# A change to a kernel

A Trainium2 kernel in raw Bass. Each change is traced through the code before it is run; then its result is given, and at the end why.

## The inputs

From the reference program:

~~~python
kernel_name = 'mk_sandwich_d1_jaxref_r8_a1d1c3'
~~~

The reference program's inputs, by name, type and shape:

~~~text
L0_attn_x: float32 [16, 512, 128]
L0_attn_Wq: float32 [128, 128]
L0_attn_bq: float32 [128]
L0_attn_Wk: float32 [128, 32]
L0_attn_bk: float32 [32]
L0_attn_Wv: float32 [128, 32]
L0_attn_bv: float32 [32]
L0_attn_Wo: float32 [128, 128]
L0_attn_bo: float32 [128]
L0_ffn_wqkv: float32 [2, 128, 1536]
L0_ffn_q_scale: float32 [2, 64]
L0_ffn_k_scale: float32 [2, 64]
L0_ffn_wo: float32 [2, 512, 128]
L0_ffn_ln_g: float32 [2, 128]
L0_ffn_ln_b: float32 [2, 128]
L0_ffn_w1: float32 [2, 128, 682]
L0_ffn_b1: float32 [2, 682]
L0_ffn_w2: float32 [2, 341, 128]
L0_ffn_b2: float32 [2, 128]
~~~

## The kernel

This version passes the check below. Parts that the changes do not touch are left out, as marked.

~~~python
from contextlib import ExitStack
import numpy as np
import concourse.bass as bass
from concourse import mybir
F32 = mybir.dt.float32
F32R = mybir.dt.float32r
BF16 = mybir.dt.bfloat16
I32 = mybir.dt.int32
ALU = mybir.AluOpType
ACT = mybir.ActivationFunctionType
AX = mybir.AxisListType.X
P = 128
B, T, D = 16, 512, 128
TT = T // P
EPS = 1e-5
MASKED = -1e30
# ... lines 17 to 22 left out
ROWS = P // G1
# ... lines 24 to 45 left out
    def __init__(self, parts):
        self.parts = parts
        self.base, self.k = 0, 0
    def body(self, b):
        p1, p2, p3 = self.parts
        self.base = p1 if isinstance(b, int) and b == 0 else b * (p1 + p2 + p3) + (p1 - p3)
        self.k = 0
    def epilogue(self):
        p1, p2, p3 = self.parts
        self.base, self.k = B * (p1 + p2 + p3) - p3, 0
# ... lines 56 to 64 left out
    def one(b, slot, first=False, last=False):
        for t in tallies:
            t.body(b)
        body(b, slot, first, last)
        for t in tallies:
            t.check(sum(t.parts) - (t.parts[2] if first else 0) - (t.parts[0] if last else 0))
    one(0, 0, first=True)
# ... lines 72 to 78 left out
def sandwich_kernel(nc, x, Wq, bq, Wk, bk, Wv, bv, Wo, bo, wqkv, q_scale, k_scale, wo, ln_g, ln_b, w1, b1, w2, b2,
# ... lines 80 to 82 left out
    with ExitStack() as whole:
        def sem(name):
            return whole.enter_context(nc.semaphore(name))
        def resident(name, shape, dt=F32):
            return whole.enter_context(nc.sbuf_tensor(name, shape, dt))
        ident = resident("ident", [P, P])
        ident_bf = resident("ident_bf", [P, P], BF16)
# ... lines 90 to 103 left out
    for instruction in rsqrt_steps(dve, y, v, t):
        step(instruction())
def causal_attention(nc, sem, ident, ident_bf, x1_v, u, x_v, Wq, bq, Wk, bk, Wv, bv, Wo, bo, cos1, sin1):
    with ExitStack() as ctx:
        def sb(name, shape, dt=F32):
            return ctx.enter_context(nc.sbuf_tensor("a_" + name, shape, dt))
        def banks(name, n):
            return ctx.enter_context(nc.psum_tensor("a_" + name, [P, n, 512], F32))
# ... lines 112 to 127 left out
        qT = sb("qT", [P, 2, J1, T], F32R)
        qmT = sb("qmT", [P, 2, T], F32R)
        kT = sb("kT", [P, 2, G1, T], F32R)
        v = sb("v", [P, 2, TT, G1, ROWS])
        probs = sb("probs", [P, 2, NU, 512])
        oT = sb("oT", [P, 2, T])
        rden = sb("rden", [P, TT, G1])
# ... lines 135 to 141 left out
        s_bank = banks("s", 2)
        st_bank = banks("st", 3)
        o_bank = banks("o", 1)[:, 0]
# ... lines 145 to 152 left out
        LOADS, CONSTS_MADE = 10, 13
# ... lines 154 to 158 left out
            def task(name, *args):
                if name in tasks:
                    tasks[name](*args)
# ... lines 162 to 214 left out
        nothing = lambda *a: None
# ... lines 216 to 307 left out
            def step(instruction, stats=False):
                n = steps.next()
                if not isinstance(n, int) or n > 0:
                    dve.wait_ge(dve_step, n)
                    if stats:
                        dve.memset(pause[:], 0.0)
                instruction().then_inc(dve_step, 1)
# ... lines 315 to 324 left out
            def normed(dst, src, which, whole=None):
                for t in range(TT):
                    last = dve.tensor_scalar(dst(t), src(t), mv_2[:, which, t, 0:1], rstd_2[:, which, t:t + 1], ALU.subtract, ALU.mult)
                    if whole and not t:
                        last.then_inc(whole, 1)
                return last
# ... lines 331 to 359 left out
            def scores(b, slot, j, c):
                i, gs = CHUNKS[c]
                n = (b * J1 + j) * NCH + c
                dve.wait_ge(scores_filled, n + 1)
                w = (i + 1) * P
                dve.tensor_reduce(qpack[:, slot, i, j, gs[0]:gs[-1] + 1, NEG_MAX],
                                  s_bank[:, (j * NCH + c) % 2, 0:w * len(gs)].rearrange("p (g s) -> p g s", g=len(gs)),
                                  AX, ALU.max, negate=True).then_inc(maxed, 1)
# ... lines 368 to 399 left out
        def _(pe):
# ... lines 401 to 434 left out
            def max_turn(b, slot, j):
                pe.wait_ge(maxed, (b * J1 + j + 1) * NCH)
                act_turn(lambda t: qpack[:, slot, t, j, :, :].rearrange("p g r -> p (g r)"))
# ... lines 438 to 475 left out
            def o_turn(b, slot, j):
                pe.wait_ge(o_copied, b * J1 + j + 1)
                n = for_dve.next()
                pe.wait_ge(dve_bank_copied, n)
                for t in range(TT):
                    last = pe.transpose(dve_bank[:, t * P:(t + 1) * P], oT[:, j % 2, t * P:(t + 1) * P], ident[:])
                last.then_inc(dve_bank_filled, 1)
                steps.next()
# ... lines 484 to 502 left out
            program(pe, [for_act, for_dve, steps], scores, units, dict(
                norm=norm, x_turn=x_turn, project=project, k_turn=k_turn, q_turn=q_turn, max_turn=max_turn, pv=pv,
                o_turn=o_turn, attn_turn=attn_turn, out_project=out_project, last_norms=last_norms, u_turn=u_turn))
DEPTH, HEADS, DH, WIN = 2, 8, 64, 64
INNER = HEADS * DH
PAIRS = HEADS // 2
HID = int(D * 4 * 2 / 3)
HC = -(-HID // P)
HREST = HID - (HC - 1) * P
SPAN = P + WIN
QK_SCALE = 8.0
def xpos_tables():
    half = np.arange(0, DH, 2, dtype=np.float32)
# ... lines 516 to 518 left out
    base = ((half + 0.4 * DH) / (1.4 * DH)).astype(np.float64)
    scale = base[None, :] ** (((t - T // 2) / float(WIN // 2)).astype(np.float64)[:, None])
    two = lambda a, sign=1.0: np.concatenate([sign * a, a], axis=1)
    q_by, k_by = scale * QK_SCALE, 1.0 / scale
# ... lines 523 to 550 stand in the diff
    @property
    def at(self):
        return {c: self.base[c] + self.k[c] for c in COUNTED}
    def task(self, name, l, b, slot, *args):
        if name == "project":
            self.projected[args] = self.at
        if name in self.tasks:
            self.tasks[name](l, b, slot, *args, at=self.projected[args] if name == "sums" else self.at)
# ... lines 559 to 567 stand in the diff
            if isinstance(b, int):
                self.k[c] += b * whole
            else:
# ... lines 571 to 581 stand in the diff
        begins = before and isinstance(here[1], int) and here[1] == 0
        for s in range(STEPS2):
            if ends and s == 0:
# ... lines 585 to 617 stand in the diff
            self.layer(l)
            self.body((l, B - 1), 1, (l, B - 2), (l + 1, 0))
            self.body((l + 1, 0), 0, (l, B - 1), (l + 1, 1))
        l = DEPTH - 1
# ... lines 622 to 632 stand in the diff
        def sb(name, shape, dt=F32):
            return ctx.enter_context(nc.sbuf_tensor("b_" + name, shape, dt))
        def banks(name, n):
            return ctx.enter_context(nc.psum_tensor("b_" + name, [P, n, 512], F32))
        w_high = sb("w_high", [D, 3 * INNER], F32R)
        w_low = sb("w_low", [D, 3 * INNER], F32R)
# ... lines 639 to 670 stand in the diff
        stats, mv, pause = sb("stats", [P, TT, 6]), sb("mv", [P, TT, 2]), sb("pause", [P, 1])
        var, rstd, tmp4 = (sb(n, [P, TT]) for n in ("var", "rstd", "tmp4"))
        hid = sb("hid", [P, HC, T])
# ... lines 674 to 710 stand in the diff
            def load(sem, count, loads):
                assert len(loads) == count
                for dst, src in loads:
                    sp.dma_start(dst, src).then_inc(sem, 16)
            def load_attn(l, b, slot, at):
# ... lines 716 to 718 left out
                load(attn_loaded, ATTN_LOADS, [
                    (tab, tab2), (w_raw, one(Wqkv, l).rearrange("a p n -> (a p) n")),
                    (scales[:, 0, :], one(q_scale, l).to_broadcast([P, DH])),
                    (scales[:, 1, :], one(k_scale, l).to_broadcast([P, DH]))])
# ... lines 723 to 729 stand in the diff
                    loads += [(w1[:, half, 0:HID], one(W1, l)[:, :, half * HID:(half + 1) * HID].rearrange("a p n -> (a p) n")),
                              (b1r[:, half, 0:HID], one(B1, l)[:, half * HID:(half + 1) * HID])]
                load(ffn_loaded, FFN_LOADS, loads)
            def load_products(l, b, slot, at):
                if at_start(l, b):
                    sp.wait_ge(w2_zeroed, 1)
                else:
                    sp.wait_ge(x_freed, at["x"])
                load(products_loaded, PRODUCT_LOADS, [
# ... lines 739 to 770 stand in the diff
                pool.wait_ge(w1_freed, at["w1"] + 1)
                if not at_start(l, b) or i > 0:
                    pool.wait_ge(c_made, n)
# ... lines 774 to 781 left out
                                                  table(x, lo), ALU.mult)
                last.then_inc(pool_step, 1)
# ... lines 784 to 790 stand in the diff
            def weights_attn(l, b, slot, at):
                act.wait_ge(attn_loaded, (l + 1) * ATTN_LOADS * 16)
                act.copy(w_high[:], w_raw).then_inc(split_made, 1)
            def weights_ffn(l, b, slot, at):
# ... lines 795 to 798 left out
            def h(l, b, slot, at):
                act.copy(h_high[LOW, :], ds_u(b, LOW, slice(0, T))).then_inc(high_made, 1)
                act.copy(h_high[UP, 1:T], ds_u(b, UP, slice(0, T - 1))).then_inc(high_made, 1)
# ... lines 802 to 808 stand in the diff
                    act.wait_ge(ss_made, n)
                if not at_start(l, b) or i >= 2:
                    act.wait_ge(a_made, n - 1)
                    act.wait_ge(c_made, n - 1)
                act.activation(sq[:], w_banks[:], ACT.Square).then_inc(squared, 1)
# ... lines 814 to 844 stand in the diff
                act.copy(h2[UP, 1:T], x2[UP, 0:T - 1]).then_inc(h2_made, 1)
            def gates(l, b, slot, at):
                for c, (name, bank) in enumerate(work_banks):
# ... lines 848 to 859 stand in the diff
                    self.n = at["dve"]
                def __call__(self, instruction):
# ... lines 862 to 864 left out
            def weights_attn(l, b, slot, at):
# ... lines 866 to 877 left out
            def weights_ffn(l, b, slot, at):
                step = Steps(at)
# ... lines 880 to 902 left out
            def rs_(l, b, slot, at):
                step = Steps(at)
# ... lines 905 to 907 left out
            def scale(l, b, slot, i, at):
                n = seq(l, b) * TT + i
                dve.wait_ge(c_made, n + 1)
# ... lines 911 to 942 stand in the diff
            def stat(l, b, slot, at):
                step = Steps(at)
# ... lines 945 to 955 left out
            def rstd_(l, b, slot, at):
# ... lines 957 to 959 left out
            def values(l, b, slot, at):
                for c, (name, bank) in enumerate(work_banks):
                    dve.wait_ge(filled[name], at[name] + 1)
                    r = slice(0, P if c < HC - 1 else HREST)
                    dve.scalar_tensor_tensor(hid[r, c, :], bank[r, :], bias[r, c:c + 1], hid[r, c, :], ALU.add,
                                             ALU.mult).then_inc(freed[name], 1)
            def down(l, b, slot, at):
# ... lines 967 to 978 stand in the diff
                if not at_start(l, b):
                    for name in freed:
                        pe.wait_ge(freed[name], at[name])
                for half in range(2):
                    for c in range(HC):
                        r = P if c < HC - 1 else HREST
# ... lines 985 to 991 stand in the diff
            def project(l, b, slot, i, at):
                if i == 0:
                    pe.wait_ge(low_made, seq(l, b) + 1)
# ... lines 995 to 1070 stand in the diff
                last.then_inc(x_filled, 1)
            def stat(l, b, slot, at):
                pe.wait_ge(h2_made, seq(l, b) + 1)
# ... lines 1074 to 1077 left out
            def rstd_(l, b, slot, at):
# ... lines 1079 to 1088 left out
            def gates(l, b, slot, at):
                pe.wait_ge(x_freed, at["x"])
                up(1, at)
            def values(l, b, slot, at):
                up(0, at)
            def down(l, b, slot, at):
                pe.wait_ge(x_freed, at["x"])
# ... lines 1096 to 1103 stand in the diff
        sb = lambda name, shape: ctx.enter_context(nc.sbuf_tensor("c_" + name, shape, F32))
        groups, tiles = B // GROUP, GROUP * TT
        uf = sb("uf", [D, 2, GROUP, T])
# ... lines 1107 to 1111 left out
        rstd, shift = (sb(n, [P, 2, tiles]) for n in ("rstd", "shift"))
        pause = sb("pause", [P, 1])
        bank = ctx.enter_context(nc.psum_tensor("c_bank", [P, 2, GROUP, TT * D], F32))
        copied, turned, dve_step, normed, made = (sem("c_" + n) for n in "copied turned dve_step normed made".split())
# ... lines 1116 to 1132 left out
            def one(g, slot, first, last):
                if not last:
                    load(g + 1, 1 - slot)
                sp.wait_ge(made, g + 1)
                sp.dma_start(of_group(out_v, g), y[:, slot].rearrange("p s (i d) -> p s i d", i=TT)).then_inc(stored[slot], 16)
# ... lines 1138 to 1143 left out
            def copy(g, slot):
                if not early(g):
                    act.wait_ge(turned, g - 1)
                act.copy(uf[:, slot], of_group(u, g)).then_inc(copied, 1)
# ... lines 1148 to 1162 left out
            def one(g, slot, first, last):
                pool.wait_ge(loaded[slot], (g - slot) * 8 + 16)
                pool.wait_ge(normed, g + 1)
                pool.tensor_tensor(y[:, slot], y[:, slot], x1[:, slot], ALU.add).then_inc(made, 1)
# ... lines 1167 to 1169 left out
            def one(g, slot, first, last):
                pe.wait_ge(copied, g + 1)
                if not early(g):
                    pe.wait_ge(normed, g - 1)
                for n in range(tiles):
                    t = slice(n % TT * P, (n % TT + 1) * P)
                    last_one = pe.transpose(bank[:, slot, n // TT, t], uf[:, slot, n // TT, t], ident[:])
                last_one.then_inc(turned, 1)
# ... lines 1178 to 1182 left out
                def step(instruction):
                    instruction.then_inc(dve_step, 1)
                    count[0] = count[0] + 1
                    dve.wait_ge(dve_step, count[0])
# ... lines 1187 to 1201 left out
def kernel(**inputs):
# ... lines 1203 to 1210 left out
    args = [nc.dram_tensor(n, a.shape, _mybir.dt.from_np(a.dtype), kind="ExternalInput").ap() for n, a in arrays.items()]
    args.append(nc.dram_tensor("out_0", (B, T, D), _mybir.dt.float32, kind="ExternalOutput").ap())
# ... lines 1213 to 1215 left out
~~~

## The check

Each version is built for the chip and then run in the instruction-level simulator with its race detector on. The run must end, and the outputs must be finite and agree with the reference within bounds. A version can fail by a data race, a semaphore race, a deadlock, NaN or inf, wrong values, a read of memory that it has not written, or a refusal by the build. The simulator fills memory that was never written with NaN and refuses most reads of bytes that still belong to an earlier tile. The race detector takes semaphore waits and drains, with what follows from them, as order. Queue order serves between TensorE's matmuls and transposes, except in the row-tile case below; on another engine it does not order a compute instruction's write after an earlier compute instruction's read, whatever the distance. It also counts as data races, when nothing orders them, two engines on one PSUM bank and 32-partition quadrant, reads included; two matmuls from different row tiles of one tiling mode into one bank and quadrant; and two Pool instructions in which different Q7 cores both read or both write the same 16 partitions, the cores being counted from each operand's start partition. A wait on an engine's compute instruction covers its earlier compute instructions. Most reads of SBUF or PSUM bytes last written under another tensor's name are refused, padding included.

## Change 1, to the kernel above

~~~diff
--- before.py
+++ after.py
@@ -523,28 +523,32 @@
     rows = np.stack([np.stack([two(wave(angle) * q_by, sign), two(wave(angle) * k_by, sign)], axis=1)
                      for wave, sign in ((np.cos, 1.0), (np.sin, -1.0))], axis=1)
     return np.ascontiguousarray(rows.reshape(TT, P, 2, 2, DH).transpose(1, 0, 2, 3, 4).astype(np.float32))
-STEPS2 = 2 * HEADS
+STEPS2 = 16
+WINS = T // WIN
+VW = DH + 2
 NORM2 = 2 + 11
 USES = {
     "weights_ffn": dict(w0=1, w1=1, x=1, dve=1),
     "project": dict(w0=1, w1=1, x=1), "rs": dict(dve=1 + 11), "turn": dict(w0=1, w1=1),
-    "recip": dict(dve=3), "den": dict(x=1), "spread": dict(w0=1, w1=1, x=1), "spread_last": dict(x=1), "out": dict(x=1),
+    "max_turn": dict(x=1), "o_norm": dict(dve=1), "o_turn": dict(w0=1), "out": dict(x=1),
     "stat": dict(x=1, dve=NORM2), "rstd": dict(x=1), "gates": dict(w0=1, w1=1, x=1), "values": dict(w0=1, w1=1, x=1),
     "down": dict(x=1),
 }
-PART1B = [(1, "h"), (2, "low"), (3, "project", 0), (4, "sums", 0), (4, "project", 1), (5, "sums", 1),
-          (5, "project", 2), (7, "sums", 2), (7, "project", 3), (9, "sums", 3), (9, "rs"), (9, "scale", 0),
-          (11, "scale", 1), (11, "scale", 2), (11, "turn", 0), (12, "turn", 1), (12, "scale", 3), (13, "turn", 2),
-          (14, "turn", 3)]
-PART3B = [(0, "recip"), (1, "den"), (2, "spread"), (3, "spread_last"), (4, "out"), (4, "shift"), (7, "stat"),
-          (9, "rstd"), (10, "gates"), (11, "values"), (12, "down")]
+PREPARE = [(1, "h"), (2, "low"), (3, "project", 0), (4, "sums", 0), (4, "project", 1), (5, "sums", 1),
+           (5, "project", 2), (7, "sums", 2), (7, "project", 3), (8, "v_shift"), (9, "sums", 3), (9, "rs"), (9, "scale", 0),
+           (11, "scale", 1), (11, "scale", 2), (11, "turn", 0), (12, "turn", 1), (12, "scale", 3), (13, "turn", 2),
+           (14, "turn", 3)]
+ATTEND = [(0, "scores", 0), (1, "scores", 1), (2, "scores", 2), (3, "scores", 3), (4, "max_turn"), (5, "probs", 0),
+          (6, "pv", 0), (6, "o_norm", 0), (7, "probs", 1), (7, "pv", 1), (7, "o_norm", 1), (8, "o_turn", 0),
+          (8, "pv", 2), (8, "o_norm", 2), (9, "probs", 2), (9, "pv", 3), (9, "o_norm", 3), (10, "o_turn", 1),
+          (10, "pv", 4), (10, "o_norm", 4), (11, "probs", 3), (11, "pv", 5), (11, "o_norm", 5), (12, "o_turn", 2),
+          (12, "pv", 6), (12, "o_norm", 6), (13, "pv", 7), (13, "o_norm", 7), (15, "o_turn", 3)]
+FINISH = [(0, "out"), (1, "shift"), (3, "stat"), (5, "rstd"), (6, "gates"), (7, "values"), (9, "down")]
 COUNTED = ("w0", "w1", "x", "dve")
-TOTALS = {c: tuple(sum(USES.get(t[1], {}).get(c, 0) for t in part) for part in (PART1B, PART3B)) for c in COUNTED}
+TOTALS = {c: tuple(sum(USES.get(t[1], {}).get(c, 0) for t in part) for part in (PREPARE, ATTEND, FINISH)) for c in COUNTED}
 class Walk:
-    def __init__(self, eng, scores, turn_probs, pv, tasks, copies_first=False, sequences=True):
-        self.eng, self.scores, self.turn_probs, self.pv, self.tasks = eng, scores, turn_probs, pv, tasks
-        self.copies_first = copies_first
-        self.sequences = sequences
+    def __init__(self, eng, tasks):
+        self.eng, self.tasks = eng, tasks
         self.projected = {}
         self.base = dict.fromkeys(COUNTED, 0)
         self.k = dict.fromkeys(COUNTED, 0)
@@ -559,9 +563,9 @@
         for c, n in USES.get(name, {}).items():
             self.k[c] += n
     def enter(self, l, b, after_last=False):
-        for c, (p1, p3) in TOTALS.items():
+        for c, (p1, p2, p3) in TOTALS.items():
             w = USES["weights_ffn"].get(c, 0)
-            whole = p1 + p3
+            whole = p1 + p2 + p3
             early = isinstance(b, int) and b == 0 and not (isinstance(l, int) and l == 0)
             self.base[c] = l * (B * whole + w)
             self.k[c] = 0 if early else w
@@ -571,11 +575,6 @@
                 self.base[c] = self.base[c] + b * whole
             first = isinstance(l, int) and isinstance(b, int) and l == b == 0
             self.k[c] += (0 if after_last else p1) - (0 if first else p3)
-    def lagging(self, here, before, slot, s, lag, do):
-        if s >= lag:
-            do(*here, slot, s - lag)
-        elif before:
-            do(*before, 1 - slot, s - lag + STEPS2)
     def body(self, here, slot, before, after):
         self.enter(*here)
         ends = before and isinstance(here[1], int) and here[1] == B - 1 and after
@@ -585,33 +584,29 @@
                 self.task("load_attn", *after, slot)
             if ends and s == 2:
                 self.task("weights_attn", *after, slot)
-            for at, name, *args in PART3B:
+            for at, name, *args in FINISH:
                 if at == s and before:
                     self.task(name, *before, 1 - slot, *args)
                     if begins and name == "out":
                         self.task("load_ffn", *here, slot)
                     if begins and name == "down":
                         self.task("load_products", *here, slot)
-            self.lagging(here, before, slot, s, 2, self.turn_probs)
-            if self.copies_first:
-                self.lagging(here, before, slot, s, 3, self.pv)
-            self.scores(*here, slot, s, at=self.at)
-            if not self.copies_first:
-                self.lagging(here, before, slot, s, 3, self.pv)
-            for at, name, *args in PART1B:
+            for at, name, *args in ATTEND:
+                if at == s:
+                    self.task(name, *here, slot, *args)
+            for at, name, *args in PREPARE:
                 if at == s and after:
                     self.task(name, *after, 1 - slot, *args)
         if begins:
             self.task("weights_ffn", *here, slot)
     def layer(self, l):
-        if self.sequences:
-            with self.eng.Fori(1, B - 2, 2) as b:
-                self.body((l, b), 1, (l, b - 1), (l, b + 1))
-                self.body((l, b + 1), 0, (l, b), (l, b + 2))
+        with self.eng.Fori(1, B - 2, 2) as b:
+            self.body((l, b), 1, (l, b - 1), (l, b + 1))
+            self.body((l, b + 1), 0, (l, b), (l, b + 2))
     def run(self):
         for name in ("load_attn", "load_ffn", "load_products", "weights_attn", "weights_ffn"):
             self.task(name, 0, 0, 0)
-        for _, name, *args in PART1B:
+        for _, name, *args in PREPARE:
             self.task(name, 0, 0, 0, *args)
         self.body((0, 0), 0, None, (0, 1))
         with self.eng.Fori(0, DEPTH - 1) as l:
@@ -622,11 +617,7 @@
         self.layer(l)
         self.body((l, B - 1), 1, (l, B - 2), None)
         self.enter(l, B, after_last=True)
-        for s in range(STEPS2, STEPS2 + 3):
-            if s < STEPS2 + 2:
-                self.turn_probs(l, B - 1, 1, s - 2)
-            self.pv(l, B - 1, 1, s - 3)
-        for _, name, *args in PART3B:
+        for _, name, *args in FINISH:
             self.task(name, l, B - 1, 1, *args)
 def local_layers(nc, sem, ident, ident_bf, u, Wqkv, q_scale, k_scale, Wo, ln_g, ln_b, W1, B1, W2, B2, tab2):
     with ExitStack() as ctx:
@@ -639,32 +630,35 @@
         wo = sb("wo", [P, PAIRS, D])
         w1c = sb("w1c", [D, 2, HC * P])
         w2 = sb("w2", [P, HC, D])
+        w1 = sb("w1", [D, 2, HC * P])
+        b1r = sb("b1r", [1, 2, HC * P])
+        b2r = sb("b2r", [1, D])
         g_col, b_col = sb("g_col", [D, 1]), sb("b_col", [D, 1])
         bias = sb("bias", [P, 8])
         scales = sb("scales", [P, 2, DH])
         tabs = sb("tabs", [P, TT, 2, 2, DH])
         center = sb("center", [D, D])
-        ones = sb("ones", [P, ROWS])
-        sel_f = sb("sel_f", [P, 2 * HEADS, DH])
-        sel = sb("sel", [P, PAIRS, P], F32R)
-        mask_q = sb("mask_q", [P, 2, SPAN], BF16)
+        ones = sb("ones", [P, 1])
+        sel = sb("sel", [P, HEADS, P], F32R)
+        span = sb("span", [P, SPAN], BF16)
+        mask_q = sb("mask_q", [P, TT, P], BF16)
+        mask_k = sb("mask_k", [P, TT, 2, WIN], BF16)
         h_high, h_low = sb("h_high", [D, T], F32R), sb("h_low", [D, T], F32R)
         raw = sb("raw", [P, 2, 2, INNER])
         sq = sb("sq", [P, 2, INNER])
         part_b = sb("part_b", [P, 2, INNER])
         qk = sb("qk", [P, TT, 2, INNER])
         ss, rs, tmp = (sb(n, [P, TT * 2 * HEADS]) for n in ("ss", "rs", "tmp"))
-        qT = sb("qT", [P, 2, PAIRS, 2, T])
-        kT = sb("kT", [P, 2, PAIRS, T])
-        v = sb("v", [P, 2, TT, INNER])
-        neg_max = sb("neg_max", [P, 2, HEADS, TT])
-        dens = sb("dens", [P, 2, HEADS, TT])
-        probs = sb("probs", [P, 2, 2, WIN + SPAN])
-        pT = sb("pT", [P, 2, 2 * P + 2 * WIN])
-        o_raw = sb("o_raw", [P, PAIRS, T])
-        rden = sb("rden", [P, HEADS, TT])
-        rpack = sb("rpack", [P, TT, P])
-        rT = sb("rT", [P, T], F32R)
+        qT = sb("qT", [P, 2, PAIRS, T])
+        kT = sb("kT", [P, 2, PAIRS, WIN + T])
+        v = sb("v", [P, 2, TT, HEADS, VW])
+        v_even = sb("v_even", [P, 2, TT, HEADS, VW])
+        neg_max = sb("neg_max", [P, TT, P])
+        mT = sb("mT", [P, T], F32R)
+        pT = sb("pT", [P, 2, 2, T])
+        sel_f = pT[:, 0].rearrange("p a (h n) -> p (a h) n", n=P)
+        rden = sb("rden", [P, TT])
+        o = sb("o_norm", [P, 2, TT, 2, DH])
         oT = sb("oT", [P, PAIRS, T])
         x2 = sb("x2", [D, T])
         h2 = sb("h2", [D, T])
@@ -674,37 +668,31 @@
         idle = qk[:].rearrange("p i x n -> p (i x n)")
         tab = idle[:, 0:TT * 4 * DH].rearrange("p (i s x d) -> p i s x d", i=TT, s=2, x=2)
         w_raw = idle[:, TT * 4 * DH:TT * 4 * DH + 3 * INNER]
-        idle = oT[:].rearrange("p c t -> p (c t)")
-        w1 = idle[:, 0:2 * HC * P].rearrange("p (h n) -> p h n", h=2)
-        b1r = idle[0:1, 2 * HC * P:4 * HC * P].rearrange("p (h n) -> p h n", h=2)
-        b2r = idle[0:1, 4 * HC * P:4 * HC * P + D]
         w_banks = banks("w", 2)
         x_bank = banks("x", 1)[:, 0]
         s_bank = banks("s", 2)
-        pt_bank = banks("pt", 2)
+        st_bank = banks("st", 2)
         o_bank = banks("o", 1)[:, 0]
         w0_bank, w1_bank = w_banks[:, 0], w_banks[:, 1]
-        (consts_made, qT_zeroed, w2_zeroed, attn_loaded, ffn_loaded, products_loaded, w0_filled, w0_freed, w1_filled, w1_freed, x_filled, x_freed, dve_step, high_made,
-         low_made, split_made, tabs_made, squared, ss_made, a_made, pool_step, c_made, scaled, scores_filled, maxed,
-         probs_made, pt_filled, pt_copied, pv_done, o_copied, h2_made) = (sem("b_" + n) for n in
-         """consts_made qT_zeroed w2_zeroed attn_loaded ffn_loaded products_loaded w0_filled w0_freed w1_filled w1_freed x_filled x_freed dve_step high_made
-         low_made split_made tabs_made squared ss_made a_made pool_step c_made scaled scores_filled maxed
-         probs_made pt_filled pt_copied pv_done o_copied h2_made""".split())
+        (consts_made, w2_zeroed, attn_loaded, ffn_loaded, products_loaded, w0_filled, w0_freed, w1_filled, w1_freed,
+         x_filled, x_freed, dve_step, high_made, low_made, split_made, tabs_made, squared, ss_made, a_made, pool_step,
+         c_made, scaled, scores_filled, maxed, probs_filled, probs_made, v_shifted, pv_done, o_normed, h2_made) = (
+            sem("b_" + n) for n in
+            """consts_made w2_zeroed attn_loaded ffn_loaded products_loaded w0_filled w0_freed w1_filled w1_freed
+            x_filled x_freed dve_step high_made low_made split_made tabs_made squared ss_made a_made pool_step
+            c_made scaled scores_filled maxed probs_filled probs_made v_shifted pv_done o_normed h2_made""".split())
         work_banks = (("w0", w0_bank), ("w1", w1_bank), ("x", x_bank))
         filled = dict(w0=w0_filled, w1=w1_filled, x=x_filled)
         freed = dict(w0=w0_freed, w1=w1_freed, x=x_freed)
-        nothing = lambda *a, **k: None
         seq = lambda l, b: l * B + b
-        chunk = lambda l, b, s: seq(l, b) * STEPS2 + s
         at_start = lambda l, b: isinstance(l, int) and isinstance(b, int) and l == b == 0
         ATTN_LOADS, FFN_LOADS, PRODUCT_LOADS = 4, 7, 3
-        CONSTS_MADE = 18
+        CONSTS_MADE = 27
         block = ctx.enter_context(nc.Block())
         def ds_u(b, rows, cols):
             return u[rows, bass.ds(b, 1), cols].rearrange("p a t -> p (a t)")
         LOW, UP = slice(0, DH), slice(DH, P)
-        def window(k):
-            return slice(2 * P + (1 - k) * WIN, 2 * P + (2 - k) * WIN)
+        half_rows = lambda n: slice(DH * (n % 2), DH * (n % 2) + DH)
         @block.sync
         def _(sp):
             one = lambda a, l: a[bass.ds(l, 1)]
@@ -723,7 +711,7 @@
             def load_ffn(l, b, slot, at):
                 if not at_start(l, b):
                     sp.wait_ge(x_freed, at["x"])
-                loads = [(b2r, one(B2, l)),
+                loads = [(b2r[:], one(B2, l)),
                          (g_col[:], one(ln_g, l).rearrange("a (p n) -> (a p) n", n=1)),
                          (b_col[:], one(ln_b, l).rearrange("a (p n) -> (a p) n", n=1))]
                 for half in range(2):
@@ -739,32 +727,47 @@
                     (wo[:], one(Wo, l).rearrange("a (c p) n -> p (a c) n", p=P)),
                     (w2[0:HREST, HC - 1, :], one(W2, l)[:, (HC - 1) * P:HID, :].rearrange("a p n -> (a p) n")),
                     (w2[:, 0:HC - 1, :], one(W2, l)[:, 0:(HC - 1) * P, :].rearrange("a (c p) n -> p (a c) n", p=P))])
-            Walk(sp, nothing, nothing, nothing, dict(load_attn=load_attn, load_ffn=load_ffn, load_products=load_products),
-                 sequences=False).run()
+            def v_shift(l, b, slot, at):
+                if at_start(l, b):
+                    sp.wait_ge(consts_made, CONSTS_MADE)
+                sp.wait_ge(x_freed, at["x"])
+                sp.dma_start(v_even[LOW, slot], v[LOW, slot]).then_inc(v_shifted, 16)
+                sp.dma_start(v_even[UP, slot, 1:TT], v[UP, slot, 0:TT - 1]).then_inc(v_shifted, 16)
+            Walk(sp, dict(load_attn=load_attn, load_ffn=load_ffn, load_products=load_products, v_shift=v_shift)).run()
         @block.gpsimd
         def _(pool):
             pool.memset(w2[:], 0.0).then_inc(w2_zeroed, 1)
-            zero = [center[:], mask_q[:], sel_f[:], probs[:], rpack[:], h_high[:].bitcast(F32),
+            zero = [center[:], span[:], sel_f, neg_max[:], kT[:, :, :, 0:WIN], v_even[:], h_high[:].bitcast(F32),
                     h_low[:].bitcast(F32), h2[:], hid[:]]
             for a in zero:
                 pool.memset(a, 0.0).then_inc(consts_made, 1)
             pool.memset(ones[:], 1.0).then_inc(consts_made, 1)
-            n = len(zero) + 1
-            pool.wait_ge(consts_made, n)
-            select = lambda a, op, fill, base, pattern, mult: pool.affine_select(
-                out=a, in_=a, compare_op=op, fill=fill, base=base, pattern=pattern, channel_multiplier=mult).then_inc(consts_made, 1)
+            pool.memset(v[:, :, :, :, DH:VW], 1.0).then_inc(consts_made, 1)
+            count = [len(zero) + 2]
+            def made(instruction):
+                instruction.then_inc(consts_made, 1)
+                count[0] += 1
+                pool.wait_ge(consts_made, count[0])
+            pool.wait_ge(consts_made, count[0])
+            select = lambda a, op, fill, base, pattern, mult: made(pool.affine_select(
+                out=a, in_=a, compare_op=op, fill=fill, base=base, pattern=pattern, channel_multiplier=mult))
             select(center[:], ALU.not_equal, 1.0, 0, [[-1, D]], 1)
-            for half in range(2):
-                select(sel_f[:, half * HEADS:(half + 1) * HEADS, :], ALU.not_equal, 1.0, -half * HEADS, [[-1, HEADS], [0, DH]], 1)
-            select(mask_q[:], ALU.is_ge, MASKED, 0, [[0, 2], [1, SPAN]], -1)
-            pool.wait_ge(consts_made, n + 4)
-            select(mask_q[:], ALU.is_ge, MASKED, WIN, [[0, 2], [-1, SPAN]], 1)
-            pool.tensor_tensor(sel[:].rearrange("p c n -> p (c n)"), sel_f[:, 0:HEADS, :].rearrange("p h d -> p (h d)"),
-                               sel_f[:, HEADS:2 * HEADS, :].rearrange("p h d -> p (h d)"), ALU.add).then_inc(consts_made, 1)
-            pool.tensor_scalar(center[:], center[:], -1.0 / D, None, ALU.add).then_inc(consts_made, 1)
-            pool.wait_ge(consts_made, n + 7)
-            select(mask_q[:, 1, :], ALU.is_ge, MASKED, -WIN, [[1, SPAN]], 0)
-            assert n + 8 == CONSTS_MADE, n + 8
+            select(sel_f, ALU.not_equal, 1.0, 0, [[-1, HEADS], [0, P]], 1)
+            select(span[:], ALU.is_ge, MASKED, 0, [[1, SPAN]], -1)
+            select(span[:], ALU.is_ge, MASKED, WIN, [[-1, SPAN]], 1)
+            made(pool.tensor_copy(sel[:], sel_f))
+            made(pool.tensor_scalar(center[:], center[:], -1.0 / D, None, ALU.add))
+            wide = lambda rows, lo, hi, count: span[rows, lo:hi].rearrange("p (a c) -> p a c", a=1).to_broadcast([DH, count, hi - lo])
+            made(pool.memset(mask_q[LOW, 0, 0:WIN], MASKED))
+            made(pool.tensor_copy(mask_q[LOW, 0, WIN:P], span[LOW, WIN:P]))
+            made(pool.tensor_copy(mask_q[LOW, 1:TT, :], wide(LOW, 0, P, TT - 1)))
+            made(pool.tensor_copy(mask_q[UP, :, :], wide(UP, WIN, SPAN, TT)))
+            made(pool.memset(mask_k[UP, 0, 0, :], MASKED))
+            made(pool.tensor_copy(mask_k[UP, 1:TT, 0, :], wide(UP, P, SPAN, TT - 1)))
+            made(pool.tensor_copy(mask_k[LOW, :, 0, :], wide(LOW, 0, WIN, TT)))
+            made(pool.tensor_copy(mask_k[LOW, :, 1, :], wide(LOW, WIN, P, TT)))
+            made(pool.tensor_copy(mask_k[UP, :, 1, :], wide(UP, WIN, P, TT)))
+            assert count[0] == CONSTS_MADE, count
             def project(l, b, slot, i, at):
                 n = seq(l, b) * TT + i
                 pool.wait_ge(w0_freed, at["w0"] + 1)
@@ -784,7 +787,7 @@
                 pool.wait_ge(pool_step, n + 1)
                 pool.wait_ge(a_made, n + 1)
                 pool.tensor_tensor(qk[:, i], qk[:, i], part_b[:], ALU.add).then_inc(c_made, 1)
-            Walk(pool, nothing, nothing, nothing, dict(project=project)).run()
+            Walk(pool, dict(project=project)).run()
         @block.scalar
         def _(act):
             act.wait_ge(consts_made, CONSTS_MADE)
@@ -802,7 +805,7 @@
             def project(l, b, slot, i, at):
                 n = seq(l, b) * TT + i
                 act.wait_ge(x_filled, at["x"] + 1)
-                act.copy(v[:, slot, i, :], x_bank).then_inc(x_freed, 1)
+                act.copy(v[:, slot, i, :, 0:DH], x_bank.rearrange("p (h d) -> p h d", d=DH)).then_inc(x_freed, 1)
                 act.wait_ge(w0_filled, at["w0"] + 1)
                 act.wait_ge(w1_filled, at["w1"] + 1)
                 if not at_start(l, b) or i >= 1:
@@ -814,31 +817,24 @@
                 act.copy(raw[:, i % 2, 0, :], w0_bank).then_inc(w0_freed, 1)
                 act.copy(raw[:, i % 2, 1, :], w1_bank).then_inc(w1_freed, 1)
             def turn(l, b, slot, i, at):
+                act.wait_ge(w0_filled, at["w0"] + 1)
+                act.copy(qT[:, slot, :, i * P:(i + 1) * P],
+                         w0_bank.rearrange("p (c t) -> p c t", c=PAIRS)).then_inc(w0_freed, 1)
                 act.wait_ge(w1_filled, at["w1"] + 1)
-                act.copy(kT[:, slot, :, i * P:(i + 1) * P],
+                act.copy(kT[:, slot, :, WIN + i * P:WIN + (i + 1) * P],
                          w1_bank.rearrange("p (c t) -> p c t", c=PAIRS)).then_inc(w1_freed, 1)
-            def scores(l, b, slot, s, at):
-                h, c = divmod(s, 2)
-                act.wait_ge(maxed, chunk(l, b, s) + 1)
-                for k in range(2):
-                    last = act.activation(probs[:, c, k, WIN:WIN + SPAN], s_bank[:, c, k * SPAN:(k + 1) * SPAN], ACT.Exp,
-                                          bias=neg_max[:, slot, h, 2 * c + k:2 * c + k + 1],
-                                          accum_out=dens[:, slot, h, 2 * c + k:2 * c + k + 1])
-                last.then_inc(probs_made, 1)
-            def turn_probs(l, b, slot, s):
-                c, n = s % 2, chunk(l, b, s)
-                act.wait_ge(pt_filled, n + 1)
-                if not at_start(l, b) or s >= 2:
-                    act.wait_ge(pv_done, n - 1)
-                w = 2 * P + (1 + c) * WIN
-                act.copy(pT[:, c, 0:w], pt_bank[:, c, 0:w]).then_inc(pt_copied, 1)
-            def pv(l, b, slot, s):
-                if s % 4 == 3:
-                    act.wait_ge(pv_done, chunk(l, b, s) + 1)
-                    act.copy(o_raw[:, s // 4, :], o_bank).then_inc(o_copied, 1)
-            def den(l, b, slot, at):
+            def max_turn(l, b, slot, at):
                 act.wait_ge(x_filled, at["x"] + 1)
-                act.copy(rT[:], x_bank).then_inc(x_freed, 1)
+                act.copy(mT[:], x_bank).then_inc(x_freed, 1)
+            def probs(l, b, slot, p, at):
+                n = seq(l, b) * PAIRS + p
+                act.wait_ge(probs_filled, n + 1)
+                if not at_start(l, b) or p >= 2:
+                    act.wait_ge(pv_done, 2 * (n - 1))
+                act.activation(pT[:, p % 2], st_bank[:], ACT.Exp).then_inc(probs_made, 1)
+            def o_turn(l, b, slot, p, at):
+                act.wait_ge(w0_filled, at["w0"] + 1)
+                act.copy(oT[:, p, :], w0_bank).then_inc(w0_freed, 1)
             def shift(l, b, slot, at):
                 act.wait_ge(x_freed, at["x"])
                 act.copy(h2[LOW, :], x2[LOW, :])
@@ -848,12 +844,10 @@
                     act.wait_ge(filled[name], at[name] + 1)
                     r = slice(0, P if c < HC - 1 else HREST)
                     act.activation(hid[r, c, :], bank[r, :], ACT.Gelu, bias=bias[r, HC + c:HC + c + 1]).then_inc(freed[name], 1)
-            Walk(act, scores, turn_probs, pv, dict(weights_attn=weights_attn, weights_ffn=weights_ffn, h=h, project=project, turn=turn, den=den,
-                                                   shift=shift, gates=gates), copies_first=True).run()
+            Walk(act, dict(weights_attn=weights_attn, weights_ffn=weights_ffn, h=h, project=project, turn=turn,
+                           max_turn=max_turn, probs=probs, o_turn=o_turn, shift=shift, gates=gates)).run()
         @block.vector
         def _(dve):
-            dve.memset(qT[:], 0.0).then_inc(qT_zeroed, 1)
-            dve.wait_ge(qT_zeroed, 1)
             dve.wait_ge(consts_made, CONSTS_MADE)
             class Steps:
                 def __init__(self, at):
@@ -911,32 +905,17 @@
                 a = qk[:, i].rearrange("p x (h d) -> p (x h) d", d=DH)
                 dve.tensor_tensor(a, a, rs[:, i * 16:(i + 1) * 16].rearrange("p (h a) -> p h a", a=1).to_broadcast([P, 16, DH]),
                                   ALU.mult).then_inc(scaled, 1)
-            def turn(l, b, slot, i, at):
-                dve.wait_ge(w0_filled, at["w0"] + 1)
-                for a, r in enumerate((LOW, UP)):
-                    last = dve.tensor_copy(qT[r, slot, :, a, i * P:(i + 1) * P], w0_bank[r, :].rearrange("p (c t) -> p c t", c=PAIRS))
-                last.then_inc(w0_freed, 1)
-            def scores(l, b, slot, s, at):
-                h, c = divmod(s, 2)
-                dve.wait_ge(scores_filled, chunk(l, b, s) + 1)
-                dve.tensor_reduce(neg_max[:, slot, h, 2 * c:2 * c + 2], s_bank[:, c, 0:2 * SPAN].rearrange("p (i k) -> p i k", i=2),
-                                  AX, ALU.max, negate=True).then_inc(maxed, 1)
-            def recip(l, b, slot, at):
+            def scores(l, b, slot, p, at):
+                dve.wait_ge(scores_filled, seq(l, b) * PAIRS + p + 1)
+                dve.tensor_reduce(neg_max[:, :, 2 * p:2 * p + 2].rearrange("p i a -> p a i"),
+                                  s_bank[:].rearrange("p a (i k) -> p a i k", i=TT), AX, ALU.max, negate=True).then_inc(maxed, 1)
+            def o_norm(l, b, slot, h, at):
                 step = Steps(at)
-                dve.wait_ge(probs_made, chunk(l, b, STEPS2))
-                step(dve.reciprocal(rden[:], dens[:, slot]))
-                high = rpack[:, :, 0:HEADS].rearrange("p i h -> p h i")
-                step(dve.tensor_copy(high.bitcast(F32R), rden[:]))
-                step(dve.tensor_tensor(rpack[:, :, HEADS:2 * HEADS].rearrange("p i h -> p h i"), rden[:], high, ALU.subtract))
-            def normed(p, l, b, at, bank, name):
-                dve.wait_ge(o_copied, seq(l, b) * PAIRS + p + 1)
-                dve.wait_ge(filled[name], at[name] + 1)
-                dve.tensor_tensor(oT[:, p, :], o_raw[:, p, :], bank, ALU.mult).then_inc(freed[name], 1)
-            def spread(l, b, slot, at):
-                for p, (name, bank) in enumerate(work_banks):
-                    normed(p, l, b, at, bank, name)
-            def spread_last(l, b, slot, at):
-                normed(PAIRS - 1, l, b, at, x_bank, "x")
+                dve.wait_ge(pv_done, seq(l, b) * HEADS + h + 1)
+                heads = o_bank[:, 0:TT * VW].rearrange("p (i d) -> p i d", i=TT)
+                step(dve.reciprocal(rden[:], heads[:, :, DH]))
+                dve.tensor_tensor(o[:, h // 2 % 2, :, h % 2, :], heads[:, :, 0:DH],
+                                  rden[:].rearrange("p (i a) -> p i a", a=1).to_broadcast([P, TT, DH]), ALU.mult).then_inc(o_normed, 1)
             def out(l, b, slot, at):
                 dve.wait_ge(x_filled, at["x"] + 1)
                 dve.tensor_tensor(x2[:], ds_u(b, slice(0, P), slice(0, T)), x_bank, ALU.add).then_inc(x_freed, 1)
@@ -967,12 +946,11 @@
                 dve.wait_ge(x_filled, at["x"] + 1)
                 dve.scalar_tensor_tensor(ds_u(b, slice(0, P), slice(0, T)), x_bank, bias[:, 6:7], x2[:], ALU.add,
                                          ALU.add).then_inc(x_freed, 1)
-            Walk(dve, scores, nothing, nothing, dict(weights_attn=weights_attn, weights_ffn=weights_ffn, low=low, sums=sums, rs=rs_, scale=scale, turn=turn,
-                 recip=recip, spread=spread, spread_last=spread_last, out=out, stat=stat, rstd=rstd_, values=values, down=down)).run()
+            Walk(dve, dict(weights_attn=weights_attn, weights_ffn=weights_ffn, low=low, sums=sums, rs=rs_, scale=scale,
+                           scores=scores, o_norm=o_norm, out=out, stat=stat, rstd=rstd_, values=values, down=down)).run()
         @block.tensor
         def _(pe):
             pe.wait_ge(consts_made, CONSTS_MADE)
-            pe.wait_ge(qT_zeroed, 1)
             def weights_ffn(l, b, slot, at):
                 pe.wait_ge(ffn_loaded, (l + 1) * FFN_LOADS * 16)
                 pe.wait_ge(products_loaded, (l + 1) * PRODUCT_LOADS * 16)
@@ -985,7 +963,7 @@
                         col = x_bank[0:r, half * HC + c:half * HC + c + 1]
                         pe.matmul(col, w1[:, half, c * P:c * P + r], b_col[:], start=True, stop=False)
                         pe.matmul(col, b1r[:, half, c * P:c * P + r], ones[0:1, 0:1], start=False, stop=True)
-                pe.matmul(x_bank[:, 6:7], b2r, ones[0:1, 0:1], start=True, stop=True).then_inc(x_filled, 1)
+                pe.matmul(x_bank[:, 6:7], b2r[:], ones[0:1, 0:1], start=True, stop=True).then_inc(x_filled, 1)
                 pe.wait_ge(dve_step, at["dve"] + 1)
                 pe.matmul(w0_bank[:, 0:HID], center[:], w1[:, 0, 0:HID], start=True, stop=True).then_inc(w0_filled, 1)
                 pe.matmul(w1_bank[:, 0:HID], center[:], w1[:, 1, 0:HID], start=True, stop=True).then_inc(w1_filled, 1)
@@ -995,76 +973,79 @@
                 if i == 0 and isinstance(b, int) and b == 0:
                     pe.wait_ge(split_made, l * 2 + 2)
                 t = slice(i * P, (i + 1) * P)
-                for o, name, bank in ((2, "x", x_bank), (0, "w0", w0_bank), (1, "w1", w1_bank)):
+                for o_, name, bank in ((2, "x", x_bank), (0, "w0", w0_bank), (1, "w1", w1_bank)):
                     pe.wait_ge(freed[name], at[name])
-                    cols = slice(o * INNER, (o + 1) * INNER)
+                    cols = slice(o_ * INNER, (o_ + 1) * INNER)
                     pe.matmul(bank, h_high[:, t], w_high[:, cols], start=True, stop=False)
                     pe.matmul(bank, h_high[:, t], w_low[:, cols], start=False, stop=False)
                     pe.matmul(bank, h_low[:, t], w_high[:, cols], start=False, stop=True).then_inc(filled[name], 1)
             def turn(l, b, slot, i, at):
                 pe.wait_ge(scaled, seq(l, b) * TT + i + 1)
-                for x, (o, fl) in enumerate(((w0_bank, w0_filled), (w1_bank, w1_filled))):
+                for x, (bank, fl) in enumerate(((w0_bank, w0_filled), (w1_bank, w1_filled))):
                     pe.wait_ge((w0_freed, w1_freed)[x], at[("w0", "w1")[x]])
                     for p in range(PAIRS):
-                        last = pe.transpose(o[:, p * P:(p + 1) * P], qk[:, i, x, p * P:(p + 1) * P], ident[:])
+                        last = pe.transpose(bank[:, p * P:(p + 1) * P], qk[:, i, x, p * P:(p + 1) * P], ident[:])
                     last.then_inc(fl, 1)
-            def scores(l, b, slot, s, at):
-                h, c = divmod(s, 2)
-                if s == 0:
+            def scores(l, b, slot, p, at):
+                if p == 0:
                     pe.wait_ge(w0_freed, at["w0"])
                     pe.wait_ge(w1_freed, at["w1"])
-                if not at_start(l, b) or s >= 2:
-                    pe.wait_ge(probs_made, chunk(l, b, s) - 1)
-                for k in range(2):
-                    i = 2 * c + k
-                    out = s_bank[:, c, k * SPAN:(k + 1) * SPAN]
-                    pe.matmul(out, ident_bf[:], mask_q[:, int(i == 0), :], start=True, stop=False)
-                    before = WIN if i else 0
-                    last = pe.matmul(out[:, WIN - before:SPAN], qT[:, slot, h // 2, h % 2, i * P:(i + 1) * P],
-                                     kT[:, slot, h // 2, i * P - before:(i + 1) * P], start=False, stop=True)
+                if not at_start(l, b) or p:
+                    pe.wait_ge(maxed, seq(l, b) * PAIRS + p)
+                for a in range(2):
+                    pe.matmul(s_bank[:, a, :], ident_bf[:], mask_q[:].rearrange("p i c -> p (i c)"), start=True, stop=True)
+                for w in range(WINS):
+                    for a in range(2):
+                        last = pe.matmul(s_bank[half_rows(w), a, w // 2 * P:(w // 2 + 1) * P],
+                                         qT[half_rows(a), slot, p, w * WIN:(w + 1) * WIN],
+                                         kT[half_rows(a), slot, p, w * WIN:(w + 2) * WIN], start=False, stop=True,
+                                         skip_group_check=True)
                 last.then_inc(scores_filled, 1)
-            def turn_probs(l, b, slot, s):
-                h, c = divmod(s, 2)
-                n = chunk(l, b, s)
-                pe.wait_ge(probs_made, n + 1)
-                if not at_start(l, b) or s >= 2:
-                    pe.wait_ge(pt_copied, n - 1)
-                for k in range(2):
-                    last = pe.transpose(pt_bank[:, c, k * P:(k + 1) * P], probs[:, c, k, P:2 * P], ident[:])
-                    if c or k:
-                        last = pe.transpose(pt_bank[:, c, window(k)], probs[0:WIN, c, k, 0:P], ident[0:WIN, 0:WIN])
-                last.then_inc(pt_filled, 1)
-            def pv(l, b, slot, s):
-                h, c = divmod(s, 2)
-                pe.wait_ge(pt_copied, chunk(l, b, s) + 1)
-                if s % 4 == 0 and not (at_start(l, b) and s == 0):
-                    pe.wait_ge(o_copied, seq(l, b) * PAIRS + s // 4)
-                rows = (LOW, UP)[h % 2]
-                for k in range(2):
-                    i = 2 * c + k
-                    vh = lambda tile: v[:, slot, tile, h * DH:(h + 1) * DH]
-                    last = pe.matmul(o_bank[rows, i * P:(i + 1) * P], vh(i), pT[:, c, k * P:(k + 1) * P], start=True,
-                                     stop=(i == 0), skip_group_check=True)
-                    if i:
-                        last = pe.matmul(o_bank[rows, i * P:i * P + WIN], vh(i - 1), pT[:, c, window(k)], start=False,
-                                         stop=True, skip_group_check=True)
-                last.then_inc(pv_done, 1)
-            def den(l, b, slot, at):
-                pe.wait_ge(dve_step, at["dve"])
+            def max_turn(l, b, slot, at):
+                pe.wait_ge(maxed, (seq(l, b) + 1) * PAIRS)
                 pe.wait_ge(x_freed, at["x"])
                 for i in range(TT):
-                    last = pe.transpose(x_bank[:, i * P:(i + 1) * P], rpack[:, i, :], ident[:])
+                    last = pe.transpose(x_bank[:, i * P:(i + 1) * P], neg_max[:, i, :], ident[:])
                 last.then_inc(x_filled, 1)
-            def spread_pair(p, at, bank, name):
-                pe.wait_ge(freed[name], at[name])
-                pe.matmul(bank, sel[:, p, :], rT[:], start=True, stop=True).then_inc(filled[name], 1)
-            def spread(l, b, slot, at):
-                pe.wait_ge(x_freed, at["x"])
-                for p, (name, bank) in enumerate(work_banks):
-                    spread_pair(p, at, bank, name)
-            def spread_last(l, b, slot, at):
-                spread_pair(PAIRS - 1, at, x_bank, "x")
+            def probs(l, b, slot, p, at):
+                if p == 0:
+                    pe.wait_ge(x_freed, at["x"])
+                if not at_start(l, b) or p:
+                    pe.wait_ge(probs_made, seq(l, b) * PAIRS + p)
+                for a in range(2):
+                    pe.matmul(st_bank[:, a, :], ident_bf[:], mask_k[:].rearrange("p i e c -> p (i e c)"), start=True, stop=True)
+                for a in range(2):
+                    pe.matmul(st_bank[:, a, :], sel[:, 2 * p + a, :], mT[:], start=False, stop=True, skip_group_check=True)
+                for w in range(WINS):
+                    for a in range(2):
+                        end = min((w + 2) * WIN, T)
+                        last = pe.matmul(st_bank[half_rows(w), a, w * WIN:end],
+                                         kT[half_rows(a), slot, p, (w + 1) * WIN:(w + 2) * WIN],
+                                         qT[half_rows(a), slot, p, w * WIN:end], start=False, stop=True, skip_group_check=True)
+                last.then_inc(probs_filled, 1)
+            def pv(l, b, slot, h, at):
+                p, a = divmod(h, 2)
+                n = seq(l, b) * HEADS + h
+                if a == 0:
+                    pe.wait_ge(probs_made, seq(l, b) * PAIRS + p + 1)
+                if h == 0:
+                    pe.wait_ge(v_shifted, (seq(l, b) + 1) * 32)
+                if not at_start(l, b) or h:
+                    pe.wait_ge(o_normed, n)
+                for w in range(WINS):
+                    i = w // 2
+                    values_ = (v if w % 2 else v_even)[:, slot, i, h, :]
+                    last = pe.matmul(o_bank[half_rows(w), i * VW:(i + 1) * VW], pT[:, p % 2, a, w * WIN:(w + 1) * WIN], values_,
+                                     start=True, stop=True)
+                last.then_inc(pv_done, 1)
+            def o_turn(l, b, slot, p, at):
+                pe.wait_ge(o_normed, seq(l, b) * HEADS + 2 * p + 2)
+                pe.wait_ge(w0_freed, at["w0"])
+                for i in range(TT):
+                    last = pe.transpose(w0_bank[:, i * P:(i + 1) * P], o[:, p % 2, i].rearrange("p a d -> p (a d)"), ident[:])
+                last.then_inc(w0_filled, 1)
             def out(l, b, slot, at):
+                pe.wait_ge(w0_freed, at["w0"])
                 pe.wait_ge(x_freed, at["x"])
                 for p in range(PAIRS):
                     last = pe.matmul(x_bank, wo[:, p, :], oT[:, p, :], start=(p == 0), stop=(p == PAIRS - 1))
@@ -1096,8 +1077,8 @@
                 for c in range(HC):
                     last = pe.matmul(x_bank, w2[:, c, :], hid[:, c, :], start=(c == 0), stop=(c == HC - 1))
                 last.then_inc(x_filled, 1)
-            Walk(pe, scores, turn_probs, pv, dict(weights_ffn=weights_ffn, project=project, turn=turn, den=den,
-                 spread=spread, spread_last=spread_last, out=out, stat=stat, rstd=rstd_, gates=gates, values=values, down=down)).run()
+            Walk(pe, dict(weights_ffn=weights_ffn, project=project, turn=turn, scores=scores, max_turn=max_turn, probs=probs,
+                          pv=pv, o_turn=o_turn, out=out, stat=stat, rstd=rstd_, gates=gates, values=values, down=down)).run()
 GROUP = 4
 def last_norm(nc, sem, ident, u, x1_v, out_v):
     with ExitStack() as ctx:
~~~

### Trace

1. Hunks in order.
- Constants: `STEPS2 = 16`, `WINS = 8`, `VW = 66`, new `USES`; lists `PREPARE`, `ATTEND`, `FINISH`; three-part `TOTALS`.
- `Walk`: lagging removed, `whole = p1 + p2 + p3`, SP walks every sequence.
- SBUF: own `w1`, `b1r`, `b2r`; new `span`, `mask_k`, `v_even`, `mT`, `o`; padded `kT`; `sel_f` aliases `pT[:, 0]`.
- PSUM: `st_bank` replaces `pt_bank`.
- Semaphores: new `probs_filled`, `v_shifted`, `o_normed`; `qT_zeroed` gone; `CONSTS_MADE = 27`.
- SP: `v_shift`, two SBUF-to-SBUF DMAs.
- Pool: zero list, masks, `made`.
- ACT: `turn` copies `qT`; new `max_turn`, `probs`, `o_turn`.
- DVE: new `scores`, `o_norm`.
- PE: new `scores`, `max_turn`, `probs`, `pv`, `o_turn`; `out` waits `w0_freed`.

2. Counts. `zero` has 10 entries, so `count` starts at 12; four selects, two `made` ops and nine mask writes give 27, as asserted. PSUM banks: 2+1+2+2+1 = 8. Every Pool constant instruction after the memsets waits for its predecessor through `made`. The Pool copies keep input and output on the same partitions.

3. Walk counters. For `x`: p1 = 4, p2 = 1, p3 = 6, `weights_ffn` 1. After the prologue k = 5; `enter(0, 0)` gives 1 + 4 = 5. Body (0,0) adds 1 + 4, total 10; `enter(0, 1)` gives 1 + 11 + 4 − 6 = 10. The epilogue gives 1 + 16·11 − 6 above the layer base, leaving exactly `FINISH`. For `dve`: p1 = 12, p2 = 8, p3 = 13, and each `o_norm` takes one `step`. The lines of `Steps.__call__` are left out.

4. Does PE `scores` put two row tiles into one bank? `a = 0` reads partitions 0–63 and writes `s_bank[.., 0]`; `a = 1` reads 64–127 and writes bank 1. Each bank gets one 64-row tile only. The mask matmul before it has K = 128, another tiling mode, so the rule on row tiles of one mode does not bind and TensorE queue order serves. `probs` is laid out the same way in `st_bank`.

5. Accumulation. The mask matmul covers 128 partitions by 512 columns with `start=True`, setting every bit, so later `start=False` matmuls add. In `pv` each matmul has `start=True` and clears bits only, which the Trainium skill, "PSUM — Partial Sum Buffer", says leaves the data in place. Outputs are disjoint: rows `half_rows(w)`, columns 0–263.

6. Geometry. Window w = 3: queries 192–255, `kT` padded columns 192–319, tokens 128–255, written to UP rows of tile 1. `mask_q[UP]` is `span[64+r, 64+j]`, open for r ≤ j ≤ r + 64, which is the window. For w = 0 columns 0–63 are masked and `kT[.., 0:WIN]` is zeroed. In `probs`, key window w meets queries w and w+1 on rows of parity w, so query window 3 sees keys 2 on LOW and 3 on UP, matching `v[.., 1]`. Query window 2 sees keys 2 on LOW and 1 on UP, matching `v_even` (LOW tile 1, UP tile 0). `mask_k[LOW, :, 0]` opens j ≥ r, and `[LOW, :, 1]` opens j ≤ r, with rows as keys. The previous-window mask for row r as key and column j as query needs r ≥ j, which holds. The own-window mask needs key ≤ query, r ≤ j, which holds too. `mask_k[UP, :, 1]` is `span[64+r, 64+j]`, r ≤ j; `mask_k[UP, 1:, 0]` is `span[64+r, 128+j]`, j ≤ r. All four agree. `mT` is float32r, but any rounding of the maximum cancels between numerator and denominator.

7. First writes. `neg_max` columns 8–127 are zeroed before the transposes. `v[.., DH:VW]` holds 1.0 and `v_even[UP, slot, 0]` stays 0 against probabilities exp(−1e30) = 0. `sel_f` lies under the name `pT`; ACT waits `consts_made ≥ 27` before its first write there.

8. `s_bank` and `neg_max`. PE `scores` p waits `maxed ≥ seq·4 + p`, covering the previous reduce. Does DVE `scores` of sequence 1 overwrite `neg_max` under the transposes of sequence 0? DVE `o_norm` waits `pv_done`, whose matmuls follow those transposes on PE. Closed by `dve.wait_ge(pv_done, ...)`.

9. `pT` and `st_bank`. ACT `probs` n = 2 waits `pv_done ≥ 2`: heads 0, 1, the readers of slot 0. For n = 3 it waits 4; PE issued `pv` 3 at step 9, before `probs` 3 at step 11. For n = 4 it waits 6: heads 0–5, with 4 and 5 the slot-0 readers. `mT` is rewritten after `x_filled` from a later PE instruction than its readers.

10. `o_bank` and `o`. `pv` n waits `o_normed ≥ n`. `o_norm` 4 overwrites `o[:, 0]`, read by `o_turn` 0 at step 8; `pv` 4 at step 10 follows it on PE and `o_norm` waits on it. `o_turn` 2 (step 12) precedes nothing that writes slot 0 until the next sequence; `o_turn` 3 precedes that sequence's `pv` 2.

11. `v_shift`. It waits `x_freed ≥ at["x"]`, covering the four ACT copies into `v`. Earlier readers of `v_even[slot]` ran one body before; the awaited ACT copy followed `x_filled` from a later PE `project`. Can `v_shifted ≥ (seq+1)·32` be met by another sequence's increments? The next `v_shift` stands at step 8 and waits `project` 3 of step 7, which follows `pv` 0 (step 6) on PE. ACT's overwrite of `v[slot]` two bodies later follows PE's wait on `v_shifted`. No overlap arises.

12. `rden`, single-buffered, written and read on DVE. `o_norm` h: `step(dve.reciprocal(rden[:], ...))` writes, then `tensor_tensor` reads `rden` and increments `o_normed`. In `o_norm` h+1 the reciprocal follows `dve.wait_ge(pv_done, n + 2)`, and that `pv` waited `o_normed ≥ n + 1`. The write is ordered through PE.

13. `oT`. PE `out` of the earlier sequence reads it at step 0; ACT `o_turn` 0 at step 8 waits `w0_filled` from later transposes. `out` waits `w0_freed` for `o_turn` 3. At step 15 in a `begins` body `weights_ffn` follows; `w1` no longer aliases `oT`. `load_ffn` waits `x_freed` after `out`, long after the previous layer's readers.

14. `u` across layers. `h` for (l+1, 0) reads sequence 0, finished many bodies earlier. `down` moved from step 12 to 9 and touches another sequence than `h` and `low`. `qT[slot]` is written by `turn` at steps 11–14, a body after its readers, behind `w0_filled`.

15. Loops on SP. It now runs the inner `Fori`, with register-based waits like the other engines. `load_products` waits `x_freed` after `down`, so `wo` and `w2` are free; the next `out` comes a body later, behind PE `weights_ffn`'s wait.

16. SBUF per partition, KiB: weights 12 + 2 + 3 + 1.5 + 3 + 3 + 0.5, `tabs` 4, `sel` 4, masks 2.4, `h_*` 4, `raw` 8, `sq` 4, `part_b` 4, `qk` 16, `qT` 16, `kT` 18, `v` and `v_even` 33, `neg_max` 2, `mT` 2, `pT` 8, `o` 4, `oT` 8, `x2`, `h2` 4, `hid` 6, small ones 2: about 174. The old set was similar less about 11. The resident `u` is left out; at [128, 16, 512] fp32 it takes 32, about 206–208. Finer in bytes: printed tiles sum to roughly 178,700, plus 32,768 and 768, about 212,200 against roughly 212,992. Left-out tiles prevent an exact total.

17. Weighing. No printed line yields a certain fault. Space is close to the limit and cannot be settled. The riskiest new accesses are the 64-row matmuls, kept apart by the bank index `a`, and the `v_even` DMA, closed by `pe.wait_ge(v_shifted, (seq(l, b) + 1) * 32)`. A pass is forecast, with a space refusal or a race as the next likeliest.

Verdict before the run: it passes the check (chance of passing: 57 in 100).

### Result

The version passed the check. It also gave the right result on a Trainium2 chip.

## Why change 1 passed

A near version failed with a data race:

~~~text
RaceCondition: Serialization hazard (Pool instruction with Q7 core 4 writing SBUF partitions 64-79 then Pool instruction with Q7 core 0 writing SBUF partitions 64-79): the earlier instruction is Pool instruction #383 and engine Pool is only synchronized with Pool instructions through #370 when the current instruction issues; two Q7 cores both reading, or both writing, the same 16 SBUF partitions at the same time can corrupt data and hang the Pool engine (seen on trn2 hardware). Make the Pool engine wait for the earlier instruction's completion before it issues the current one.
Earlier instruction:
[cut]
~~~

From that version to this one (the hunks that bear on the fault; 2 others are left out):

~~~diff
--- before.py
+++ after.py
@@ -744,27 +744,29 @@
             pool.memset(ones[:], 1.0).then_inc(consts_made, 1)
             pool.memset(v[:, :, :, :, DH:VW], 1.0).then_inc(consts_made, 1)
-            pool.memset(mask_q[LOW, 0, 0:WIN], MASKED).then_inc(consts_made, 1)
-            pool.memset(mask_k[UP, 0, 0, :], MASKED).then_inc(consts_made, 1)
-            n = len(zero) + 4
-            pool.wait_ge(consts_made, n)
-            select = lambda a, op, fill, base, pattern, mult: pool.affine_select(
-                out=a, in_=a, compare_op=op, fill=fill, base=base, pattern=pattern, channel_multiplier=mult).then_inc(consts_made, 1)
+            count = [len(zero) + 2]
+            def made(instruction):
+                instruction.then_inc(consts_made, 1)
+                count[0] += 1
+                pool.wait_ge(consts_made, count[0])
+            pool.wait_ge(consts_made, count[0])
+            select = lambda a, op, fill, base, pattern, mult: made(pool.affine_select(
+                out=a, in_=a, compare_op=op, fill=fill, base=base, pattern=pattern, channel_multiplier=mult))
             select(center[:], ALU.not_equal, 1.0, 0, [[-1, D]], 1)
             select(sel_f, ALU.not_equal, 1.0, 0, [[-1, HEADS], [0, P]], 1)
             select(span[:], ALU.is_ge, MASKED, 0, [[1, SPAN]], -1)
-            pool.wait_ge(consts_made, n + 3)
             select(span[:], ALU.is_ge, MASKED, WIN, [[-1, SPAN]], 1)
-            pool.tensor_copy(sel[:], sel_f).then_inc(consts_made, 1)
-            pool.tensor_scalar(center[:], center[:], -1.0 / D, None, ALU.add).then_inc(consts_made, 1)
-            pool.wait_ge(consts_made, n + 6)
+            made(pool.tensor_copy(sel[:], sel_f))
+            made(pool.tensor_scalar(center[:], center[:], -1.0 / D, None, ALU.add))
             wide = lambda rows, lo, hi, count: span[rows, lo:hi].rearrange("p (a c) -> p a c", a=1).to_broadcast([DH, count, hi - lo])
-            pool.tensor_copy(mask_q[LOW, 1:TT, :], wide(LOW, 0, P, TT - 1)).then_inc(consts_made, 1)
-            pool.tensor_copy(mask_q[LOW, 0, WIN:P], span[LOW, WIN:P]).then_inc(consts_made, 1)
-            pool.tensor_copy(mask_q[UP, :, :], wide(UP, WIN, SPAN, TT)).then_inc(consts_made, 1)
-            pool.tensor_copy(mask_k[LOW, :, 1, :], wide(LOW, WIN, P, TT)).then_inc(consts_made, 1)
-            pool.tensor_copy(mask_k[UP, :, 1, :], wide(UP, WIN, P, TT)).then_inc(consts_made, 1)
-            pool.tensor_copy(mask_k[LOW, :, 0, :], wide(LOW, 0, WIN, TT)).then_inc(consts_made, 1)
-            pool.tensor_copy(mask_k[UP, 1:TT, 0, :], wide(UP, P, SPAN, TT - 1)).then_inc(consts_made, 1)
-            assert n + 13 == CONSTS_MADE, n + 13
+            made(pool.memset(mask_q[LOW, 0, 0:WIN], MASKED))
+            made(pool.tensor_copy(mask_q[LOW, 0, WIN:P], span[LOW, WIN:P]))
+            made(pool.tensor_copy(mask_q[LOW, 1:TT, :], wide(LOW, 0, P, TT - 1)))
+            made(pool.tensor_copy(mask_q[UP, :, :], wide(UP, WIN, SPAN, TT)))
+            made(pool.memset(mask_k[UP, 0, 0, :], MASKED))
+            made(pool.tensor_copy(mask_k[UP, 1:TT, 0, :], wide(UP, P, SPAN, TT - 1)))
+            made(pool.tensor_copy(mask_k[LOW, :, 0, :], wide(LOW, 0, WIN, TT)))
+            made(pool.tensor_copy(mask_k[LOW, :, 1, :], wide(LOW, WIN, P, TT)))
+            made(pool.tensor_copy(mask_k[UP, :, 1, :], wide(UP, WIN, P, TT)))
+            assert count[0] == CONSTS_MADE, count
             def project(l, b, slot, i, at):
                 n = seq(l, b) * TT + i
~~~

The change adds Pool writes whose operands start at partition 64 (`mask_q[UP, ...]`, `mask_k[UP, ...]`) among writes that start at partition 0. The rule comes from the check and the message. Cores are counted from each operand's start partition, so partitions 64-79 fall to core 4 in a full-height write and to core 0 in an `UP` write. Two such writes with no wait between them are a race, even into different tensors. On trn2 this has been seen to corrupt data and hang the engine, as the message says; the near version was not run on a chip.

In the near version, `pool.memset(mask_k[UP, 0, 0, :], MASKED)` was issued behind the full-height memsets, before `pool.wait_ge(consts_made, n)`. This is likely the pair; the message names only #383 and an order through #370. The lines are new in this change, so the earlier kernel's printed lines hold no counterpart.

Here `pool.wait_ge(consts_made, count[0])` waits for all 12 counted memsets, and `made` makes each later constant write wait for its predecessor, from 12 up to 27. Every `UP` write is then ordered after every full-height constant write.

The Trainium skill, "GPSIMD Engine Reference", agrees that consecutive Pool instructions are no barrier between cores.

The trace in hindsight. Step 2 decided it: it named `made` as the wait after each constant write, though not the Q7-core hazard this prevents.

One step is false.
- Step 16: "The old set was similar less about 11." By the tiles printed in the diff the old set was only about 5.5 KiB smaller. The terms listed for the new set do sum to about 174.

So step 16 alone is false. It guessed the shape of `u`, and step 3 rested on the left-out `Steps.__call__`. The build settles the space doubt, and the chip run supports the mask geometry of step 6.

To carry over. When a change adds Pool writes to operands that start at a partition other than 0, count the Q7 cores from each operand's start partition. Check that a wait or an explicit drain separates those writes from every earlier Pool write in which a different Q7 core writes the same 16 partitions, even in another tensor.
